# A change to a kernel

A Trainium2 kernel in raw Bass. Each change is traced through the code before it is run; then its result is given, and at the end why.

## The inputs

From the reference program:

~~~python
kernel_name = 'mk_perceiver_d1_seqx_r2_e246e9'
~~~

The reference program's inputs, by name, type and shape:

~~~text
x: float32 [8, 64, 512]
ctx_1024: float32 [8, 1601, 512]
L0_xattn_Wq: float32 [512, 512]
L0_xattn_bq: float32 [512]
L0_xattn_Wk: float32 [512, 512]
L0_xattn_bk: float32 [512]
L0_xattn_Wv: float32 [512, 512]
L0_xattn_bv: float32 [512]
L0_xattn_Wo: float32 [512, 512]
L0_xattn_bo: float32 [512]
L0_attn_Wk: float32 [512, 64]
L0_attn_Wv: float32 [512, 64]
L0_attn_Wq: float32 [8, 512, 64]
L0_attn_Wp: float32 [512, 512]
L0_attn_bp: float32 [512]
L0_ffn_rW: float32 [512, 8]
L0_ffn_rb: float32 [8]
L0_ffn_W1: float32 [8, 512, 2048]
L0_ffn_b1: float32 [8, 2048]
L0_ffn_W2: float32 [8, 2048, 512]
L0_ffn_b2: float32 [8, 512]
L0_ffn_sW1: float32 [2, 512, 2048]
L0_ffn_sb1: float32 [2, 2048]
L0_ffn_sW2: float32 [2, 2048, 512]
L0_ffn_sb2: float32 [2, 512]
~~~

## The kernel

This version passes the check below. Parts that the changes do not touch are left out, as marked.

~~~python
from contextlib import ExitStack
import concourse.bass as bass
from concourse import mybir
F32 = mybir.dt.float32
F32R = mybir.dt.float32r
BF16 = mybir.dt.bfloat16
U32 = mybir.dt.uint32
I32 = mybir.dt.int32
ALU = mybir.AluOpType
ACT = mybir.ActivationFunctionType
AX = mybir.AxisListType
P = 128
D = 512
NB = 8
# ... lines 15 to 20 left out
XSCALE = float(32) ** -0.5
ASCALE = float(512) ** -0.5
NE = 8
# ... lines 24 to 26 left out
NCH = PER * NB
VR = 3
NR = 8
NBLK = 15
NSH = 16
NSLOT = NCH + 2 * NSH + 1
ROUTE = NCH + 15
# ... lines 34 to 82 left out
def tile(slot, d):
    return next((t for t in range(4) if slot_of(t, d) == slot), None)
def norm(l, t):
    return t if l == 0 else 4 + 2 * t + l - 1
# ... lines 87 to 99 left out
def build(nc, x, ctx0, ctx1, ctx2, ctx3, ctx4, ctx5, wq, bq, wk, bk, wv, bv, wo, bo, ak, av, aq, ap_, abp, rw, rb,
# ... lines 101 to 103 left out
    with st:
        def sb(name, shape, dt=F32):
            return st.enter_context(nc.sbuf_tensor(name, shape, dt))
        bank = [st.enter_context(nc.psum_tensor(f"bank{i}", [P, 512], F32)) for i in range(4)]
        po = st.enter_context(nc.psum_tensor("po", [P, 2048], F32))
        bank += [po[:, 512 * i:512 * i + 512] for i in range(4)]
        ident = sb("ident", [P, P])
# ... lines 111 to 113 left out
        xres = sb("xres", [P, 4, D])
        xn = sb("xn", [P, 4, D])
        xT = sb("xT", [P, 4, D])
        stats = sb("stats", [P, 4, 6])
        mv = sb("mv", [P, 4, 2])
        sd = sb("sd", [P, 4])
        rstd = sb("rstd", [P, 4])
        bqt = sb("bqt", [P, 4])
        bqs = sb("bqs", [P, 4])
        bkt = sb("bkt", [P, 4])
        bvt = sb("bvt", [P, 4, 64])
        bot = sb("bot", [P, D])
        bpt = sb("bpt", [P, D])
# ... lines 127 to 133 stand in the diff
        identb = sb("identb", [P, P], BF16)
        b2t = sb("b2t", [10, D])
        akt = sb("akt", [P, 4, 128])
        avt = sb("avt", [P, 4, 128])
        xa = sb("xa", [P, D])
        xaT = sb("xaT", [P, 4, P])
        sm = sb("sm", [P, D])
# ... lines 141 to 144 left out
        Q2 = oT = xa
# ... lines 146 to 149 left out
        tidx = sb("tidx", [P, 4, 8], U32)
        tif = sb("tif", [P, 4, 8])
        pr = sb("pr", [P, 4, 4])
# ... lines 153 to 156 left out
        cnt = sb("cnt", [P, 8])
        nbk = sb("nbk", [P, 2, 8])
        ends = sb("ends", [P, 3, 8])
        base = sb("base", [P, 8])
# ... lines 161 to 173 stand in the diff
        wT = pT[0:10, :]
        b1r = K2[:, :, :].rearrange("p a k -> p (a k)")[:, 0:16 * NBLK].rearrange("p (k j) -> p k j", j=16)
        part1 = ExitStack()
        def sb1(name, shape, dt=F32):
            return part1.enter_context(nc.sbuf_tensor(name, shape, dt))
        wkh = sb1("wkh", [P, 4, D], F32R)
        wkl = sb1("wkl", [P, 4, D], F32R)
        wvh = sb1("wvh", [P, 4, D], F32R)
        wvl = sb1("wvl", [P, 4, D], F32R)
# ... lines 183 to 199 left out
        dacc = xn[:, :, :].rearrange("p (a c) n -> p a (c n)", a=2)
        cU = xT[:, 0, :].rearrange("p (a g q) -> p a g q", a=2, g=4)
        rden = xT[:, 1, 0:256]
        lows = xT[:, 1, 256:512].rearrange("p (g q) -> p g q", g=4)
        cT = xT[:, 2, :].rearrange("p (g q) -> p g q", g=4)
        ring = [sb(f"ring{i}", [P, 2048]) for i in range(3)]
        wsh = [sb("wsh0", [P, 2048], F32R)]
        wsl = [sb("wsl0", [P, 2048], F32R)]
        wsh.append(sb("wsh1", [P, 2048], F32R))
        wsl.append(sb("wsl1", [P, 2048], F32R))
# ... lines 210 to 218 stand in the diff
        ring += [sb(f"ring{i}", [P, 2048]) for i in range(5, 8)]
        xBh = sb("xBh", [P, 4, 256], F32R)
        xBl = sb("xBl", [P, 4, 256], F32R)
        xh, xl = (xAh, xBh), (xAl, xBl)
        hg = hr
        hTh = hh[:, :, :].rearrange("p a (b k) -> p (a b) k", b=4)
# ... lines 225 to 248 stand in the diff
        b1_in = [st.enter_context(nc.semaphore(f"b1_{k}_in")) for k in range(NBLK)]
        pj = [bank[0], bank[1]]
        uses = projections()
        use = {u: n for n, u in enumerate(uses)}
        scb = (bank[2], bank[3])
        three = ((0, 0), (0, 1), (1, 0))
        def unit_shared(s_, kind):
            return 2 * (s_ // 2) + kind
        def unit_routed(k, q, kind):
            return 32 + 8 * k + 4 * kind + q
        def unit_split(m):
            return m if m < 32 else unit_routed(*divmod(m - 32, 4), 1)
        def slot(n):
# ... lines 262 to 270 stand in the diff
            return bass.AP(tensor=va, offset=2 * D * (n % VR) + 32, ap=[[2 * D * VR, kn], [480, 2], [64, 8], [1, 32]])
        def v_read(n, kn):
            return pj[use["v", n] % 2][0:kn, :].rearrange("p (x e d) -> p e x d", x=8, e=2)
        def s_part(n, kn, l):
# ... lines 275 to 285 left out
        def sync(e):
            def load_ctx(i):
                n = width(i)
                e.dma_start(ctxt[:, 0:4 * n], ctxs[i % NPT][i // NPT]).then_inc(s["ctx_in"], 16)
            e.dma_start(wkt, wk).then_inc(s["wk_in"], 16)
            load_ctx(0)
            e.dma_start(bkt[:], bk).then_inc(s["bk_in"], 16)
            e.dma_start(xres[:], x).then_inc(s["x_in"], 16)
            e.dma_start(wvt[:], wv).then_inc(s["wv_in"], 16)
            e.dma_start(wqt[:], wq).then_inc(s["wq_in"], 16)
# ... lines 296 to 301 stand in the diff
            load_ctx(2)
            e.wait_ge(s["q_pe"], 4)
            e.dma_start(wot[:], wo).then_inc(s["wo_in"], 16)
            for n in range(NCH):
                for i in range(3, NPART):
                    if first(i - 2) - 2 == n:
                        e.wait_ge(s["cl_pool"], i - 1)
                        load_ctx(i)
                t = tile(n, 0)
                if t is not None:
                    e.wait_ge(s["wo_pe"], t + 1)
                    e.dma_start(wqt[:], aq).then_inc(s["aq_in"], 16)
                t = tile(n, 3)
                if t is not None:
                    e.wait_ge(s["q2_pe"], t + 1)
                    e.dma_start(wqt[:], ap_).then_inc(s["ap_in"], 16)
                t = tile(n, 11)
# ... lines 319 to 324 stand in the diff
                e.dma_start(ring[slot(n)][:], (w1, w2)[kind][8 + e_, q]).then_inc(ring_in[slot(n)], 16)
            def wait_slot(n):
                m = n - NR
                if m < 32:
                    e.wait_ge(s["wl_dve"], m + 1)
                else:
                    k, r = divmod(m - 32, 8)
                    kind, q = divmod(r, 4)
                    if kind == 0:
                        e.wait_ge(s["ru_pe"], 4 * k + q + 1)
                    else:
                        e.wait_ge(s["wl_dve"], 32 + 4 * k + q + 1)
            e.wait_ge(s["k_pe"], 4 * NPART)
            e.wait_ge(s["v_pe"], NCH)
            for n in range(3):
                load_shared(n)
            e.wait_ge(s["s_pe"], 2 * NCH)
            for n in range(3, 5):
                load_shared(n)
            e.wait_ge(s["p_pe"], NCH)
# ... lines 345 to 351 stand in the diff
                if n == 16:
                    e.wait_ge(s["q2_pe"], 4)
                    e.dma_start(wqt[:], ap_).then_inc(s["ap_in"], 16)
                wait_slot(n)
                load_shared(n)
            e.wait_ge(s["rt_dve"], RT_INT)
            blocks = e.value_load(kint[0:1, 15:16], min_val=0, max_val=NBLK)
            def load_block(k):
                ex = e.value_load(kint[0:1, k:k + 1], min_val=0, max_val=7)
                e.dma_start(b1r[:, k, :], b1[ex]).then_inc(b1_in[k], 16)
                for kind in (0, 1):
                    for q in range(4):
                        n = unit_routed(k, q, kind)
                        wait_slot(n)
                        e.dma_start(ring[slot(n)][:], (w1, w2)[kind][ex, q]).then_inc(ring_in[slot(n)], 16)
# ... lines 367 to 371 left out
            for t in range(4):
                e.wait_ge(s["sum_dve"], t + 1)
                e.dma_start(out[t], xres[:, t, :]).then_inc(s["out_in"], 16)
            e.wait_ge(s["out_in"], 64)
        def pool(e):
            e.memset(ident[:], 0.0).then_inc(s["const_pool"], 1)
            e.wait_ge(s["const_pool"], 1)
            e.affine_select(out=ident[:], in_=ident[:], compare_op=ALU.not_equal, fill=1.0, base=0,
                            pattern=[[-1, P]], channel_multiplier=1).then_inc(s["const_pool"], 1)
            e.wait_ge(s["const_pool"], 2)
            e.memset(mask[:], 0.0).then_inc(s["mask_pool"], 1)
            e.wait_ge(s["mask_pool"], 1)
            e.affine_select(out=mask[0:64, :], in_=mask[0:64, :], compare_op=ALU.is_ge, fill=-1e30, base=0,
                            pattern=[[-1, 64]], channel_multiplier=1).then_inc(s["mask_pool"], 1)
            e.wait_ge(s["mask_pool"], 2)
            e.affine_select(out=mask[64:128, :], in_=mask[64:128, :], compare_op=ALU.is_ge, fill=-1e30, base=0,
                            pattern=[[-1, 64]], channel_multiplier=1).then_inc(s["mask_pool"], 1)
            e.wait_ge(s["mask_pool"], 3)
            e.memset(ones[:], 1.0).then_inc(s["iota_pool"], 1)
            e.wait_ge(s["iota_pool"], 1)
            e.memset(tri[:], 1.0).then_inc(s["iota_pool"], 1)
            e.wait_ge(s["iota_pool"], 2)
            e.affine_select(out=tri[:], in_=tri[:], compare_op=ALU.is_ge, fill=0.0, base=-1, pattern=[[1, P]],
                            channel_multiplier=-1).then_inc(s["iota_pool"], 1)
            e.wait_ge(s["iota_pool"], 3)
            e.iota(iotai[:, 0:P], pattern=[[1, P]], base=0, channel_multiplier=0).then_inc(s["iota_pool"], 1)
            e.wait_ge(s["iota_pool"], 4)
# ... lines 399 to 404 stand in the diff
            e.wait_ge(s["qz_pool"], 2)
            e.memset(sel[:], 0.0).then_inc(s["sel_pool"], 1)
            for h in range(4):
                e.wait_ge(s["sel_pool"], h + 1)
                e.memset(sel[:, h, 32 * h:32 * h + 32], 1.0).then_inc(s["sel_pool"], 1)
            def context_lo(i):
                src, hi, lo = ctx_views(i)
                e.wait_ge(s["ch_act"], i + 1)
                e.tensor_tensor(lo, src, hi.bitcast(F32), ALU.subtract).then_inc(s["cl_pool"], 1)
            def sums(n):
                kn, w, y = chunk(n)[2], n % 2, (n // PER) % 2
                e.wait_ge(s["sl_dve"], n + 1)
                if n:
                    e.wait_ge(s["da_pool"], n)
                if n % PER == 0:
                    if n >= 2 * PER:
                        e.wait_ge(s["d_pe"], n // PER - 1)
                    else:
                        e.wait_ge(s["q_pe"], 4)
                    e.tensor_copy(dacc[0:kn, y, :], tt[0:kn, w, :]).then_inc(s["da_pool"], 1)
                else:
                    e.tensor_tensor(dacc[0:kn, y, :], dacc[0:kn, y, :], tt[0:kn, w, :],
                                    ALU.add).then_inc(s["da_pool"], 1)
            def biased(t):
                e.wait_ge(s["xa_dve"], 2 * t + 1)
                e.tensor_tensor(xres[:, t, :], xres[:, t, :], bpt[:], ALU.add).then_inc(s["bp_pool"], 1)
            e.memset(K2[:], 0.0).then_inc(s["k2_pool"], 1)
            context_lo(1)
            for n in range(NCH):
                for i in range(2, NPART):
                    if first(i - 1) - 2 == n:
                        context_lo(i)
                sums(n)
# ... lines 438 to 461 stand in the diff
                    e.matmul(dst[:, 0:P], identb[:], identb[:], start=True, stop=True, skip_group_check=True)
            def take(*what):
                u = use[what]
# ... lines 465 to 467 left out
            def keys(i, g):
# ... lines 469 to 471 left out
                if g == 0:
                    e.wait_ge(s["ch_act"], i + 1)
                    if i:
                        e.wait_ge(s["cl_pool"], i)
# ... lines 476 to 482 left out
                m.then_inc(s["k_pe"], 1)
# ... lines 484 to 645 left out
            def shared_down(s_):
                p, r = divmod(s_, NSH)
                un = unit_shared(s_, 1)
                if s_ % 2 == 0:
                    e.wait_ge(s["wl_dve"], un + 1)
                e.wait_ge(s["hd_dve"], 2 * s_ + 2)
                if s_ == 0:
                    e.wait_ge(s["out_dve"], 8 * NB)
                for i in range(2):
                    for t in range(2):
                        c0 = 256 * i + P * t
                        for k_, (h_, w_) in enumerate(((hh, wsh), (hh, wsl), (hl, wsh))):
                            m = e.matmul(bank[4 + 2 * p + t][:], h_[:, s_ % 4, c0:c0 + P],
                                         w_[un % 3][:, 512 * (2 * (s_ % 2) + i):512 * (2 * (s_ % 2) + i) + 512],
                                         start=(r == 0 and i == 0 and k_ == 0), stop=(r == NSH - 1 and i == 1 and k_ == 2))
                m.then_inc(s["dn_pe"], 1)
            def positions():
                e.wait_ge(s["rt_dve"], RT_SEL8)
                e.wait_ge(s["proj_read"], len(uses))
                for t in range(4):
                    for t_ in range(t + 1):
                        e.matmul(bank[0][:, 8 * t:8 * t + 8], (tri if t_ == t else ones)[:], sel8[:, t_, :],
                                 start=(t_ == 0), stop=(t_ == t))
                for t_ in range(4):
                    m = e.matmul(bank[0][:, 32:40], ones[:], sel8[:, t_, :], start=(t_ == 0), stop=(t_ == 3))
                m.then_inc(s["pos_pe"], 1)
            def turn_weights():
                e.wait_ge(s["rt_dve"], RT_W)
# ... lines 674 to 710 stand in the diff
                    output(tile(n, 0))
                if tile(n, 2) is not None:
                    turn_rows(tile(n, 2))
                if tile(n, 3) is not None:
                    self_queries(tile(n, 3))
                if tile(n, 4) is not None:
                    self_keys(tile(n, 4))
                if tile(n, 5) is not None:
                    self_scores(tile(n, 5))
                if tile(n, 8) is not None:
                    turn_attention(tile(n, 8))
                if tile(n, 9) is not None:
# ... lines 723 to 745 left out
                if NCH <= n < NCH + 2 * NSH:
                    shared_up(n - NCH)
                if n == ROUTE + 1:
# ... lines 749 to 757 stand in the diff
                e.wait_ge(s["y_dve"], t + 1)
                e.matmul(bank[4 + t][:], wT[:, P * t:P * t + P], b2t[:], start=True, stop=True, skip_group_check=True)
            e.wait_ge(s["rt_dve"], RT_INT)
            blocks = e.value_load(kint[0:1, 15:16], min_val=0, max_val=NBLK)
            def routed(k):
# ... lines 763 to 776 stand in the diff
                    for jj in range(4):
                        for c in range(4):
                            m = e.matmul(bank[q % 2][:, P * jj:P * jj + P],
# ... lines 780 to 785 stand in the diff
                    e.wait_ge(s["ge_act"], 2 * NSH)
                for q in range(4):
                    r_ = 32 + 4 * k + q
                    e.wait_ge(s["rh_dve"], 2 * (4 * k + q) + 2)
                    e.wait_ge(s["wl_dve"], r_ + 1)
                    for jj in range(4):
                        j = 4 * q + jj
                        for x_, (h_, w_) in enumerate(((hTh, wsh), (hTh, wsl), (hTl, wsh))):
# ... lines 794 to 807 stand in the diff
                routed(k)
            for k in range(NE, NBLK):
                with e.If(blocks > k):
                    routed(k)
            e.drain().then_inc(s["end_pe"], 1)
        def act(e):
            def context_hi(i):
                src, hi, lo = ctx_views(i)
                e.wait_ge(s["ctx_in"], 16 * (i + 1))
                if i == 0:
                    e.wait_ge(s["pad_dve"], 4)
                if i >= 2:
                    e.wait_ge(s["k_pe"], 4 * (i - 2) + 4)
                    e.wait_ge(s["v_pe"], first(i - 2) + chunks_of(i - 2))
                e.copy(hi, src).then_inc(s["ch_act"], 1)
            def keys_hi(i, g):
                u, n = i % 2, width(i)
                e.wait_ge(s["k_pe"], 4 * i + g + 1)
                if i == 0 and g == 0:
                    e.wait_ge(s["bk_in"], 16)
                if i >= 2 and g == 0:
                    e.wait_ge(s["s_pe"], 2 * (first(i - 2) + chunks_of(i - 2)))
# ... lines 830 to 901 left out
            for g in range(4):
                e.wait_ge(s["q_pe"], g + 1)
                e.activation(qc[:, g, :], bank[(6, 7, 2, 3)[g]][:], ACT.Identity, bias=bqs[:, g:g + 1],
                             scale=XSCALE).then_inc(s["q_act"], 1)
            for h in range(4):
                queries_hi(0, h)
            for n in range(NSLOT):
# ... lines 909 to 911 left out
                if n < NCH:
# ... lines 913 to 915 left out
                    for hb in range(2):
                        e.wait_ge(s["s_pe"], 2 * n + hb + 1)
                        e.activation(tt[0:kn, w, 512 * hb:512 * hb + 512], scb[hb][0:kn, :], ACT.Relu,
                                     scale=-1.0).then_inc(s["t_act"], 1)
# ... lines 920 to 938 left out
                for half in range(2):
                    t = tile(n, 5 + half)
                    if t is not None:
# ... lines 942 to 945 left out
                        m.then_inc(s["exp_act"], 1)
# ... lines 947 to 952 left out
                if NCH <= n < NCH + 2 * NSH:
# ... lines 954 to 958 left out
                    elif n - NCH + 2 < 32:
                        weights_hi(n - NCH + 2)
                if n == ROUTE:
                    e.wait_ge(s["rt_dve"], RT_DIFF)
                    e.activation(pr[:, :, 1], pr[:, :, 0], ACT.Exp).then_inc(s["gap_act"], 1)
# ... lines 964 to 972 stand in the diff
            def routed(k):
                y = k % 2
                for q in range(4):
# ... lines 976 to 979 left out
                    if n >= 2:
                        e.wait_ge(s["rh_dve"], 2 * (n - 2) + 2)
                    if q == 0:
                        e.wait_ge(b1_in[k], 16)
                    for jj in range(4):
                        j = 4 * q + jj
                        m = e.activation(hg[:, q % 2, P * jj:P * jj + P], bank[q % 2][:, P * jj:P * jj + P], ACT.Gelu,
                                         bias=b1r[:, k, j:j + 1])
# ... lines 988 to 1003 stand in the diff
                with e.If(blocks > k):
                    routed(k)
        def wait_weights(e, m):
# ... lines 1007 to 1013 left out
        def vector(e):
            def keys_lo(i, g):
                u, n = i % 2, width(i)
                e.wait_ge(s["kh_act"], 4 * i + g + 1)
                e.scalar_tensor_tensor(kl[:, u, g, 0:n], pj[use["k", i, g] % 2][:, 0:n], bkt[:, g:g + 1],
                                       kh[:, u, g, 0:n].bitcast(F32), ALU.add,
                                       ALU.subtract).then_inc(s["proj_read"], 1)
            def values_lo(n):
                kn = chunk(n)[2]
                e.wait_ge(s["vh_act"], n + 1)
                e.tensor_tensor(v_lo(n, kn), v_read(n, kn), v_hi(n, kn).bitcast(F32), ALU.subtract).then_inc(s["proj_read"], 1)
            def queries_lo(b, h):
                r = slice(32 * h, 32 * h + 32)
                e.wait_ge(s["qh_act"], 4 * b + h + 1)
                e.tensor_tensor(qbl[r, b % 2, :, 64 * h:64 * h + 64], qc[r, :, 64 * b:64 * b + 64],
                                qbh[r, b % 2, :, 64 * h:64 * h + 64].bitcast(F32),
                                ALU.subtract).then_inc(s["ql_dve"], 1)
            def weights(n, hb):
                kn, w, r = chunk(n)[2], n % 2, slice(512 * hb, 512 * hb + 512)
                e.wait_ge(s["ex_act"], n + 1)
                e.scalar_tensor_tensor(tt[0:kn, w, r], scb[hb][0:kn, :], 0.0, tt[0:kn, w, r], ALU.max,
                                       ALU.add).then_inc(s["f_dve"], 1)
            def weights_hi(n):
                kn = chunk(n)[2]
                e.wait_ge(s["f_dve"], 2 * n + 2)
                if n >= 2:
                    e.wait_ge(s["p_pe"], n - 1)
                e.tensor_copy(s_part(n, kn, 0), t_read(n, kn)).then_inc(s["sh_dve"], 1)
            def weights_lo(n):
                kn = chunk(n)[2]
                e.wait_ge(s["sh_dve"], n + 1)
                e.tensor_tensor(s_part(n, kn, 1), t_read(n, kn), s_part(n, kn, 0).bitcast(F32),
                                ALU.subtract).then_inc(s["sl_dve"], 1)
            def stats_of(l, t):
                e.bn_stats(stats[:, t, :], xres[:, t, :]).then_inc(s["bn_dve"], 1)
                e.wait_ge(s["bn_dve"], 2 * norm(l, t) + 1)
# ... lines 1050 to 1055 stand in the diff
                e.wait_ge(s["xt_pe"], t + 1)
                e.tensor_copy(xT[:, :, t * P:(t + 1) * P],
                              src[:].rearrange("p (c k) -> p c k", c=4)).then_inc(s["xt_dve"], 1)
            def rows_turned(t):
                e.wait_ge(s["xa_pe"], t + 1)
                e.tensor_copy(pT, pj[use["turn", t] % 2][:]).then_inc(s["proj_read"], 1)
            def self_queries(t):
                e.wait_ge(s["q2_pe"], t + 1)
                e.tensor_copy(Q2[:].rearrange("p (b h t) -> p b h t", b=2, h=4),
                              pj[use["q", t] % 2][:].rearrange("p (h b t) -> p b h t", b=2, h=4)).then_inc(s["proj_read"], 1)
            def self_keys(t):
                src = pj[use["kv", t] % 2]
                e.wait_ge(s["kv_pe"], t + 1)
                if t == 0:
                    e.wait_ge(s["k2_pool"], 1)
# ... lines 1071 to 1073 left out
            def masked(t):
                if t == 0:
                    e.wait_ge(s["mask_pool"], 3)
                e.wait_ge(s["s2_pe"], t + 1)
                e.scalar_tensor_tensor(smv, pj[use["sc", t] % 2][:].rearrange("p (a s) -> p a s", s=64), ASCALE,
                                       mask[:].unsqueeze(1).to_broadcast([P, 8, 64]), ALU.mult,
                                       ALU.add).then_inc(s["proj_read"], 1)
# ... lines 1081 to 1100 left out
            def self_output(t):
                e.wait_ge(s["pr_pe"], t + 1)
                e.wait_ge(s["bp_pool"], t + 1)
                e.tensor_tensor(xres[:, t, :], pj[use["pr", t] % 2][:], xres[:, t, :],
                                ALU.add).then_inc(s["proj_read"], 1)
            def third_turned(t):
                e.wait_ge(s["t3_pe"], t + 1)
                e.tensor_copy(pT, pj[use["t3", t] % 2][:]).then_inc(s["proj_read"], 1)
            def split_lo(t):
                c = slice(P * (t % 2), P * (t % 2) + P)
                e.wait_ge(s["xh_act"], t + 1)
                e.tensor_tensor(xl[t // 2][:, :, c], xaT[:], xh[t // 2][:, :, c].bitcast(F32),
                                ALU.subtract).then_inc(s["xl_dve"], 1)
            def gated(t):
                e.wait_ge(s["gate_pe"], t + 1)
                e.tensor_tensor(gates[:, t, :], pj[use["g", t] % 2][:, 0:8], rbt[:], ALU.add).then_inc(s["proj_read"], 1)
            def weights_split(m):
                e.wait_ge(s["wh_act"], m + 1)
                e.tensor_tensor(wsl[m % 3][:], ring[slot(unit_split(m))][:], wsh[m % 3][:].bitcast(F32),
                                ALU.subtract).then_inc(s["wl_dve"], 1)
            def hidden(s_):
                e.wait_ge(s["ge_act"], s_ + 1)
                if s_ >= 4:
                    e.wait_ge(s["dn_pe"], s_ - 3)
                elif s_ == 0:
                    e.wait_ge(s["p_pe"], NCH)
                e.tensor_copy(hh[:, s_ % 4, :], hr[:, s_ % 2, :]).then_inc(s["hd_dve"], 1)
                e.wait_ge(s["hd_dve"], 2 * s_ + 1)
                e.tensor_tensor(hl[:, s_ % 4, :], hr[:, s_ % 2, :], hh[:, s_ % 4, :].bitcast(F32),
# ... lines 1130 to 1136 stand in the diff
                y = b % 2
                if b >= 2:
                    e.wait_ge(s["cr_dve"], 12 * (b - 2) + 12)
                for h in range(4):
                    r = slice(32 * h, 32 * h + 32)
                    if part == 0:
                        e.wait_ge(s["out_act"], 4 * b + h + 1)
                        e.tensor_tensor(cU[r, y, :, :], gathered_rows(h, 0, False), lows[r, :, :],
                                        ALU.add).then_inc(s["out_dve"], 1)
                    else:
                        e.wait_ge(s["out_dve"], 8 * b + h + 1)
                        e.tensor_tensor(cU[r, y, :, :], gathered_rows(h, 1, False), cU[r, y, :, :],
                                        ALU.add).then_inc(s["out_dve"], 1)
            def denominators(b):
                e.wait_ge(s["d_pe"], b + 1)
# ... lines 1152 to 1154 left out
            def normalised(b, g):
# ... lines 1156 to 1161 left out
                if b >= 2:
                    e.wait_ge(s["wo_pe"], b // 2)
                e.tensor_tensor(cU[:, y, g, :], cU[:, y, g, :], rd, ALU.mult).then_inc(s["cr_dve"], 1)
                e.wait_ge(s["cr_dve"], 12 * b + 3 * g + 2)
                e.tensor_tensor(cT[:, g, 64 * y:64 * y + 64], cU[:, y, g, :], bvt[:, g, :],
                                ALU.add).then_inc(s["cr_dve"], 1)
            def output(t):
                e.wait_ge(s["wo_pe"], t + 1)
                e.tensor_tensor(xres[:, t, :], pj[use["w", t] % 2][:], xres[:, t, :],
                                ALU.add).then_inc(s["proj_read"], 1)
            for t_ in (cxh, cxl):
# ... lines 1173 to 1181 stand in the diff
            for c in range(2):
                e.wait_ge(s["wkh_act"], c + 1)
                e.tensor_tensor(wkl[:, 2 * c:2 * c + 2, :], wkt[:, 2 * c:2 * c + 2, :],
                                wkh[:, 2 * c:2 * c + 2, :].bitcast(F32), ALU.subtract).then_inc(s["wkl_dve"], 1)
            src, hi, lo = ctx_views(0)
            e.wait_ge(s["ch_act"], 1)
            e.tensor_tensor(lo, src, hi.bitcast(F32), ALU.subtract).then_inc(s["cl_dve"], 1)
            e.wait_ge(s["x_in"], 16)
# ... lines 1190 to 1197 left out
            e.tensor_tensor(wvl[:], wvt[:], wvh[:].bitcast(F32), ALU.subtract).then_inc(s["wvl_dve"], 1)
# ... lines 1199 to 1204 left out
            e.wait_ge(s["small_in"], 176)
# ... lines 1206 to 1211 left out
            def step(instruction):
                instruction.then_inc(s["rt_dve"], 1)
                count[0] += 1
                e.wait_ge(s["rt_dve"], count[0])
# ... lines 1216 to 1237 left out
            def block_starts():
                e.wait_ge(s["pos_pe"], 1)
# ... lines 1240 to 1245 left out
                for n_, d in enumerate((1, 2, 4)):
                    step(e.tensor_copy(ends[:, n_, 0:d], src[:, 0:d]))
                    step(e.tensor_tensor(ends[:, n_, d:8], src[:, d:8], src[:, 0:8 - d], ALU.add))
                    src = ends[:, n_, :]
                end = ends[:, 2, :]
                step(e.tensor_tensor(kcmp[:], kio[:], end.unsqueeze(1).to_broadcast([P, 15, 8]), ALU.is_ge))
                step(e.tensor_reduce(kexp[:, 0:15], kcmp[:], AX.X, ALU.add))
                step(e.tensor_scalar(kexp[:, 0:15], kexp[:, 0:15], 7.0, None, ALU.min))
                step(e.tensor_copy(kexp[:, 15:16], end[:, 7:8]))
                step(e.tensor_copy(kint[:], kexp[:]))
                step(e.tensor_tensor(base[:], end, nbk[:, 1, :], ALU.subtract))
                step(e.scalar_tensor_tensor(gsl[:], base[:].unsqueeze(1).to_broadcast([P, 4, 8]), 128.0,
# ... lines 1258 to 1294 stand in the diff
                    values_lo(n + 1)
                t = tile(n, 0)
                if t is not None:
                    if t == 0:
# ... lines 1299 to 1302 left out
                if tile(n, 1) is not None:
                    rows(1, tile(n, 1))
                if tile(n, 2) is not None:
                    rows_turned(tile(n, 2))
                if tile(n, 3) is not None:
# ... lines 1308 to 1350 left out
                if 0 < b < NB and h < 4:
# ... lines 1352 to 1354 left out
                if NCH <= n < NCH + 2 * NSH:
# ... lines 1356 to 1360 left out
                if n == ROUTE:
                    experts_chosen()
                if n == ROUTE + 1:
# ... lines 1364 to 1374 stand in the diff
            for t in range(2, 4):
                shared_sum(t)
            e.wait_ge(s["y_dve"], 4)
            blocks = e.value_load(kint[0:1, 15:16], min_val=0, max_val=NBLK)
            def routed(k):
                y = k % 2
                for q in range(4):
# ... lines 1382 to 1384 left out
                    e.wait_ge(s["rg_act"], n + 1)
                    if k:
                        e.wait_ge(s["rd_pe"], 4 * k)
                    hv = hg[:, q % 2, :].rearrange("p (j n) -> p j n", j=4)
                    e.tensor_copy(hTh[:, 4 * q:4 * q + 4, :], hv).then_inc(s["rh_dve"], 1)
# ... lines 1390 to 1404 stand in the diff
                with e.If(blocks > k):
                    routed(k)
            e.wait_ge(s["end_pe"], 1)
            for t in range(4):
                e.tensor_tensor(xres[:, t, :], bank[4 + t][:], xres[:, t, :], ALU.add).then_inc(s["sum_dve"], 1)
# ... lines 1410 to 1458 left out
~~~

## The check

Each version is built for the chip and then run in the instruction-level simulator with its race detector on. The run must end, and the outputs must be finite and agree with the reference within bounds. A version can fail by a data race, a semaphore race, a deadlock, NaN or inf, wrong values, a read of memory that it has not written, or a refusal by the build. The simulator fills memory that was never written with NaN and refuses most reads of bytes that still belong to an earlier tile.

## Change 1, to the kernel above

~~~diff
--- before.py
+++ after.py
@@ -127,7 +127,6 @@
         rbt = sb("rbt", [P, 8])
         rwt = sb("rwt", [P, 4, 8])
         b1s = sb("b1s", [P, 2, 16])
-        iota128 = sb("iota128", [P, P])
         kio = sb("kio", [P, 15, 8])
         tri = sb("tri", [P, P], BF16)
         ones = sb("ones", [P, P], BF16)
@@ -161,13 +160,15 @@
         gsl = sb("gsl", [P, 4, 8])
         gse = sb("gse", [P, 2, 4, 8])
         gs = sb("gs", [P, 2, 4])
-        gsk = sb("gsk", [P, 2, 2, 4])
+        gsi = sb("gsi", [P, 2, 4], U32)
+        pay = sb("pay", [P, 2, 4, 2])
+        zero = sb("zero", [P, 30])
+        toki = sb("toki", [P, 4], I32)
+        tab = sb("tab", [P, NBLK, 2])
+        tabi = sb("tabi", [P, NBLK], U32)
         kcmp = sb("kcmp", [P, 15, 8])
         kexp = sb("kexp", [P, 16])
         kint = sb("kint", [P, 16], I32)
-        wb = sb("wb", [P, 2, 4, 3], BF16)
-        wk_ = sb("wk_", [P, 3, 2, 4])
-        wcol = sb("wcol", [P, 2])
         xAh = sb("xAh", [P, 4, 256], F32R)
         xAl = sb("xAl", [P, 4, 256], F32R)
         iotai = xa[:, 0:256].bitcast(I32)
@@ -210,9 +211,9 @@
         ring += [sb(f"ring{i}", [P, 2048]) for i in range(3, 5)]
         hh = sb("hh", [P, 4, D], F32R)
         hl = sb("hl", [P, 4, D], F32R)
-        GT = sb("GT", [P, 2, 4, P], F32R)
-        G = sb("G", [P, 2, 4, P], BF16)
-        spare = sb("spare", [P, 840])
+        GT = sb("GT", [P, 2, D], F32R)
+        xr = sb("xr", [P, 2, D])
+        iota512 = sb("iota512", [P, D])
         hr = sb("hr", [P, 2, D])
         wsh.append(sb("wsh2", [P, 2048], F32R))
         wsl.append(sb("wsl2", [P, 2048], F32R))
@@ -225,24 +226,20 @@
         hTl = hl[:, :, :].rearrange("p a (b k) -> p (a b) k", b=4)
         yh = xAh[:, :, :].rearrange("p (a b) k -> p a (b k)", a=2)
         yl = xAl[:, :, :].rearrange("p (a b) k -> p a (b k)", a=2)
-        GA = xT[:, 0, :].rearrange("p (t k) -> p t k", t=4)
-        GB = xT[:, 1, :].rearrange("p (t k) -> p t k", t=4)
         xg = xT[:, 2:4, :].rearrange("p a (t k) -> p a t k", t=4)
-        xb0 = (bot[:].bitcast(BF16), bpt[:].bitcast(BF16))
-        xb12 = xn[:, :, :].bitcast(BF16)
-        xb = [[xb0[t // 2][:, D * (t % 2):D * (t % 2) + D] for t in range(4)],
-              [xb12[:, t, 0:D] for t in range(4)], [xb12[:, t, D:2 * D] for t in range(4)]]
-        rest = avt[:, :, :].rearrange("p c n -> p (c n)")
+        iotaw = xT[:, 0, :].bitcast(I32)
+        xrows = nc.dram_tensor("xrows", (4 * P, D), F32, kind="Internal").ap()
+        table = nc.dram_tensor("table", (NBLK * P, 2), F32, kind="Internal").ap()
         names = (
-            "wk_in wv_in wq_in wo_in aq_in ap_in x_in bk_in small_in ctx_in out_in "
-            "k_pe v_pe s_pe p_pe d_pe wo_pe xt_pe q_pe xa_pe q2_pe kv_pe s2_pe pt_pe o_pe pr_pe t3_pe gate_pe pos_pe wt_pe ga_pe gt_pe gc_pe "
+            "wk_in wv_in wq_in wo_in aq_in ap_in x_in bk_in small_in ctx_in rows_in zero_in table_in tab_in even_in odd_in out_in "
+            "k_pe v_pe s_pe p_pe d_pe wo_pe xt_pe q_pe xa_pe q2_pe kv_pe s2_pe pt_pe o_pe pr_pe t3_pe gate_pe pos_pe wt_pe tg_pe "
             "hu_pe dn_pe ru_pe rd_pe sc_pe end_pe "
             "wkh_act wvh_act ch_act kh_act t_act vh_act ln_act ex_act qh_act out_act rstd_act xt_act q_act "
-            "exp_act xh_act gap_act wT_act ge_act wh_act gw_act rg_act yh_act "
+            "exp_act xh_act gap_act wT_act ge_act wh_act rg_act yh_act "
             "pad_dve eps_dve iota_dve idb_dve wkl_dve wvl_dve cl_dve bqs_dve xr_dve proj_read f_dve sh_dve sl_dve "
             "ql_dve out_dve cr_dve bn_dve xn_dve xa_dve xt_dve sm_dve nrm_dve xl_dve rt_dve hd_dve "
-            "wl_dve xg_dve wc_dve y_dve rh_dve yl_dve sum_dve "
-            "const_pool mask_pool iota_pool qz_pool sel_pool cl_pool da_pool k2_pool bp_pool xn_pool xb_pool"
+            "zero_dve wide_dve wl_dve xg_dve gt_dve y_dve rh_dve yl_dve sum_dve "
+            "const_pool mask_pool iota_pool qz_pool sel_pool cl_pool da_pool k2_pool bp_pool wide_pool"
         ).split()
         s = {n: st.enter_context(nc.semaphore(n)) for n in names}
         ring_in = [st.enter_context(nc.semaphore(f"ring{i}_in")) for i in range(NR)]
@@ -262,9 +259,7 @@
             return n % NR
         def ring_value(n):
             return 16 * (n // NR + 1)
-        RT_DIFF, RT_SEL8, RT_W, RT_INT, RT_POS, RT_ALL, RT_BLOCK = 9, 13, 20, 36, 38, 40, 12
-        def g_value(k):
-            return RT_ALL + RT_BLOCK * (k + 1)
+        RT_DIFF, RT_SEL8, RT_W, RT_INT, RT_POS, RT_PAY, RT_TAB = 9, 13, 20, 36, 38, 44, 45
         def v_hi(n, kn):
             return bass.AP(tensor=va, offset=2 * D * (n % VR), ap=[[2 * D * VR, kn], [544, 2], [64, 8], [1, 32]])
         def v_lo(n, kn):
@@ -296,6 +291,11 @@
             for dst, src in ((bqt[:], bq), (bvt[:], bv), (bot[:], bo), (bpt[:], abp), (rbt[:], rb), (rwt[:], rw),
                              (b1s[:, 0, :], b1[8]), (b1s[:, 1, :], b1[9]), (b2t[:], b2), (akt[:], ak), (avt[:], av)):
                 e.dma_start(dst, src).then_inc(s["small_in"], 16)
+            def store_rows(t):
+                e.wait_ge(s["xa_dve"], 2 * t + 2)
+                e.dma_start(xrows[P * t:P * t + P, :], xa[:]).then_inc(s["rows_in"], 16)
+            e.wait_ge(s["zero_dve"], 1)
+            e.dma_start(table.rearrange("(p k) c -> p (k c)", p=P), zero[:]).then_inc(s["zero_in"], 16)
             e.wait_ge(s["cl_dve"], 1)
             load_ctx(1)
             e.wait_ge(s["cl_pool"], 1)
@@ -319,6 +319,8 @@
                 if t is not None:
                     e.wait_ge(s["pr_pe"], t + 1)
                     e.dma_start(wot[:], wo).then_inc(s["wo_in"], 16)
+                if tile(n, 12) is not None:
+                    store_rows(tile(n, 12))
             def load_shared(n):
                 e_, r = divmod(n % 16, 8)
                 q, kind = divmod(r, 2)
@@ -345,7 +347,10 @@
             e.wait_ge(s["da_pool"], NCH)
             for n in range(5, 8):
                 load_shared(n)
+            store_rows(2)
             for n in range(8, 32):
+                if n == 23:
+                    store_rows(3)
                 if n == 13:
                     e.wait_ge(s["wo_pe"], 4)
                     e.dma_start(wqt[:], aq).then_inc(s["aq_in"], 16)
@@ -399,6 +404,8 @@
             e.iota(iotai[:, P:P + 120], pattern=[[1, 15], [0, 8]], base=0,
                    channel_multiplier=0).then_inc(s["iota_pool"], 1)
             e.wait_ge(s["iota_pool"], 5)
+            e.iota(toki[:], pattern=[[P, 4]], base=0, channel_multiplier=1).then_inc(s["iota_pool"], 1)
+            e.wait_ge(s["iota_pool"], 6)
             e.memset(qbh[:].bitcast(F32), 0.0).then_inc(s["qz_pool"], 1)
             e.wait_ge(s["qz_pool"], 1)
             e.memset(qbl[:].bitcast(F32), 0.0).then_inc(s["qz_pool"], 1)
@@ -438,24 +445,32 @@
                 t = tile(n, 3)
                 if t is not None and t < 3:
                     biased(t)
-            def split_rows(t):
-                e.wait_ge(s["rstd_act"], 2 * norm(2, t) + 2)
-                e.tensor_scalar(xn[:, t, :], xres[:, t, :], mv[:, t, 0:1], rstd[:, t:t + 1], ALU.subtract,
-                                ALU.mult).then_inc(s["xn_pool"], 1)
-                e.wait_ge(s["xn_pool"], t + 1)
-                e.tensor_copy(xb[0][t], xn[:, t, :]).then_inc(s["xb_pool"], 1)
-                e.wait_ge(s["xb_pool"], 4 * t + 1)
-                e.tensor_tensor(rest, xn[:, t, :], xb[0][t], ALU.subtract).then_inc(s["xb_pool"], 1)
-                e.wait_ge(s["xb_pool"], 4 * t + 2)
-                e.tensor_copy(xb[1][t], rest).then_inc(s["xb_pool"], 1)
-                e.wait_ge(s["xb_pool"], 4 * t + 3)
-                e.tensor_tensor(xb[2][t], rest, xb[1][t], ALU.subtract).then_inc(s["xb_pool"], 1)
-                e.wait_ge(s["xb_pool"], 4 * t + 4)
             biased(3)
-            e.wait_ge(s["d_pe"], NB)
-            e.wait_ge(s["kv_pe"], 4)
-            for t in range(4):
-                split_rows(t)
+            e.wait_ge(s["wo_pe"], 4)
+            e.iota(iotaw, pattern=[[1, D]], base=0, channel_multiplier=0).then_inc(s["wide_pool"], 1)
+            e.wait_ge(s["rt_dve"], RT_PAY)
+            e.wait_ge(s["zero_in"], 16)
+            for n_ in range(2):
+                for t in range(4):
+                    e.indirect_dma_start(table, bass.IndirectOffsetOnAxis(ap=gsi[:, n_, t:t + 1], axis=0),
+                                         pay[:, n_, t, :], None).then_inc(s["table_in"], 16)
+            e.wait_ge(s["table_in"], 128)
+            e.dma_start(tab[:], table.rearrange("(k p) c -> p k c", p=P)).then_inc(s["tab_in"], 16)
+            blocks = e.value_load(kint[0:1, 15:16], min_val=0, max_val=NBLK)
+            def fetch(k):
+                if k == 0:
+                    e.wait_ge(s["rt_dve"], RT_TAB)
+                    e.wait_ge(s["rows_in"], 64)
+                    e.wait_ge(s["pr_pe"], 4)
+                elif k >= 2:
+                    e.wait_ge(s["tg_pe"], k - 1)
+                e.indirect_dma_start(xr[:, k % 2, :], None, xrows,
+                                     bass.IndirectOffsetOnAxis(ap=tabi[:, k:k + 1], axis=0)).then_inc(s[("even_in", "odd_in")[k % 2]], 16)
+            for k in range(NE):
+                fetch(k)
+            for k in range(NE, NBLK):
+                with e.If(blocks > k):
+                    fetch(k)
         def pe(e):
             def warm(n, dst):
                 for _ in range(n):
@@ -674,37 +689,17 @@
                 for t in range(4):
                     m = e.transpose(bank[1][0:10, 128 * t:128 * t + 128], wts[:, t, :], ident[:])
                 m.then_inc(s["wt_pe"], 1)
-            def gather(k):
-                y = k % 2
-                e.wait_ge(s["rt_dve"], g_value(k))
+            def turn_fetched(k):
+                e.wait_ge(s[("even_in", "odd_in")[k % 2]], 16 * (k // 2) + 16)
                 if k == 0:
-                    e.wait_ge(s["xb_pool"], 16)
                     e.wait_ge(s["wT_act"], 1)
                 elif k == 1:
-                    e.wait_ge(s["wc_dve"], 1)
+                    e.wait_ge(s["ge_act"], 2 * NSH)
                 else:
                     e.wait_ge(s["xg_dve"], k)
                 for c in range(4):
-                    for t in range(4):
-                        for s_ in range(3):
-                            m = e.matmul(bank[3 if k else 1][:, P * c:P * c + P], xb[s_][t][:, P * c:P * c + P], G[:, y, t, :],
-                                         start=(t == 0 and s_ == 0), stop=(t == 3 and s_ == 2))
-                m.then_inc(s["ga_pe"], 1)
-            def turn_gather(k):
-                y = k % 2
-                ba, bb = (bank[1], bank[1]) if k == 0 else (bank[1], bank[0])
-                if k == 0:
-                    e.wait_ge(s["xg_dve"], 1)
-                else:
-                    e.wait_ge(s["rg_act"], 4 * k)
-                for t in range(4):
-                    m = e.matmul(ba[:, P * t:P * t + P], G[:, y, t, :], identb[:], start=True, stop=True)
-                m.then_inc(s["gt_pe"], 1)
-                if k == 0:
-                    e.wait_ge(s["gw_act"], 1)
-                for t in range(4):
-                    m = e.matmul(bb[:, 0:3], G[:, y, t, :], wb[:, y, t, :], start=(t == 0), stop=(t == 3))
-                m.then_inc(s["gc_pe"], 1)
+                    m = e.transpose(bank[3 if k else 1][:, P * c:P * c + P], xr[:, k % 2, P * c:P * c + P], ident[:])
+                m.then_inc(s["tg_pe"], 1)
             for n in range(NSLOT):
                 early, late = key_groups(n)
                 if tile(n, 0) is not None:
@@ -749,9 +744,8 @@
                     positions()
                 if n == ROUTE + 3:
                     turn_weights()
-                if n == ROUTE + 6:
-                    gather(0)
-                    turn_gather(0)
+                if n == ROUTE + 11:
+                    turn_fetched(0)
                 if n > NCH:
                     shared_down(n - NCH - 1)
             for t in range(4):
@@ -763,14 +757,10 @@
                 y = k % 2
                 for q in range(4):
                     un = unit_routed(k, q, 0)
-                    if q >= 2:
+                    if 4 * k + q >= 2:
                         e.wait_ge(s["rg_act"], 4 * k + q - 1)
-                    elif k == 0:
-                        e.wait_ge(s["wc_dve"], 1)
-                    elif q == 0:
-                        e.wait_ge(s["wc_dve"], k + 1)
                     else:
-                        e.wait_ge(s["gw_act"], k + 1)
+                        e.wait_ge(s["rt_dve"], RT_POS)
                     e.wait_ge(ring_in[slot(un)], ring_value(un))
                     if q == 0:
                         e.wait_ge(s["xg_dve"], k + 1)
@@ -780,6 +770,8 @@
                                          ring[slot(un)][:, 512 * c + P * jj:512 * c + P * jj + P], xg[:, y, c, :],
                                          start=(c == 0), stop=(c == 3))
                     m.then_inc(s["ru_pe"], 1)
+                if k + 1 < NBLK:
+                    turn_fetched(k + 1)
                 if k:
                     e.wait_ge(s["yl_dve"], k)
                 else:
@@ -794,14 +786,11 @@
                             m = e.matmul(bank[2][:], h_[:, j, :], w_[r_ % 3][:, 512 * jj:512 * jj + 512],
                                          start=(j == 0 and x_ == 0), stop=(j == 15 and x_ == 2))
                     m.then_inc(s["rd_pe"], 1)
-                if k + 1 < NBLK:
-                    gather(k + 1)
-                    turn_gather(k + 1)
                 e.wait_ge(s["yl_dve"], k + 1)
-                e.wait_ge(s["gw_act"], k + 1)
+                e.wait_ge(s["gt_dve"], k + 1)
                 for t in range(4):
                     for x_, y_ in enumerate((yh, yl)):
-                        m = e.matmul(bank[4 + t][:], GT[:, y, t, :], y_[:, y, :], start=False, stop=True,
+                        m = e.matmul(bank[4 + t][:], GT[:, y, P * t:P * t + P], y_[:, y, :], start=False, stop=True,
                                      skip_group_check=True)
                 m.then_inc(s["sc_pe"], 1)
             for k in range(NE):
@@ -964,9 +953,6 @@
                 if n == ROUTE + 3:
                     e.wait_ge(s["wt_pe"], 1)
                     e.copy(wT, bank[1][0:10, :]).then_inc(s["wT_act"], 1)
-                if n == ROUTE + 6:
-                    e.wait_ge(s["gt_pe"], 1)
-                    e.copy(GT[:, 0, :, :], bank[1][:].rearrange("p (c k) -> p c k", c=4)).then_inc(s["gw_act"], 1)
             e.wait_ge(s["y_dve"], 4)
             e.wait_ge(s["rt_dve"], RT_INT)
             blocks = e.value_load(kint[0:1, 15:16], min_val=0, max_val=NBLK)
@@ -988,16 +974,11 @@
                     m.then_inc(s["rg_act"], 1)
                 weights_hi(32 + 4 * k + 3)
                 e.wait_ge(s["rd_pe"], 4 * k + 4)
-                e.wait_ge(s["wc_dve"], k + 1)
-                if k >= 2:
+                if k == 0:
+                    e.wait_ge(s["tab_in"], 16)
+                elif k >= 2:
                     e.wait_ge(s["sc_pe"], k - 1)
-                e.activation(yh[:, y, :], bank[2][:], ACT.Identity, scale=wcol[:, y:y + 1]).then_inc(s["yh_act"], 1)
-                if k + 1 < NBLK:
-                    e.wait_ge(s["gt_pe"], k + 2)
-                    if k >= 1:
-                        e.wait_ge(s["sc_pe"], k)
-                    e.copy(GT[:, 1 - y, :, :],
-                           bank[1][:].rearrange("p (c k) -> p c k", c=4)).then_inc(s["gw_act"], 1)
+                e.activation(yh[:, y, :], bank[2][:], ACT.Identity, scale=tab[:, k, 1:2]).then_inc(s["yh_act"], 1)
             for k in range(NE):
                 routed(k)
             for k in range(NE, NBLK):
@@ -1050,6 +1031,8 @@
                 e.bn_aggr(mv[:, t, :], stats[:, t, :]).then_inc(s["bn_dve"], 1)
             def rows(l, t):
                 e.wait_ge(s["rstd_act"], 2 * norm(l, t) + 2)
+                if l == 1 and t:
+                    e.wait_ge(s["rows_in"], 16 * t)
                 e.tensor_scalar(xa[:] if l else xn[:, t, :], xres[:, t, :], mv[:, t, 0:1], rstd[:, t:t + 1],
                                 ALU.subtract, ALU.mult).then_inc(s["xa_dve" if l else "xn_dve"], 1)
             def turned(t, src):
@@ -1130,7 +1113,6 @@
                                 ALU.subtract).then_inc(s["hd_dve"], 1)
             def shared_sum(t):
                 e.wait_ge(s["dn_pe"], NSH * (t // 2) + NSH)
-                e.wait_ge(s["xb_pool"], 4 * t + 4)
                 e.scalar_tensor_tensor(xres[:, t, :], bank[4 + t][:], 0.5, xres[:, t, :], ALU.mult,
                                        ALU.add).then_inc(s["y_dve"], 1)
             def batch_out(b, part):
@@ -1173,9 +1155,9 @@
                 for u in range(2):
                     e.memset(t_[:, u, :, 321:322].bitcast(F32), 0.0).then_inc(s["pad_dve"], 1)
             e.memset(epsb[:], EPS).then_inc(s["eps_dve"], 1)
-            e.wait_ge(s["iota_pool"], 5)
+            e.wait_ge(s["iota_pool"], 6)
             e.tensor_copy(iota8[:], iotai[:, 0:8]).then_inc(s["iota_dve"], 1)
-            e.tensor_copy(iota128[:], iotai[:, 0:P]).then_inc(s["iota_dve"], 1)
+            e.memset(zero[:], 0.0).then_inc(s["zero_dve"], 1)
             e.tensor_copy(kio[:], iotai[:, P:P + 120].rearrange("p (k e) -> p k e", e=8)).then_inc(s["iota_dve"], 1)
             e.wait_ge(s["const_pool"], 2)
             e.tensor_copy(identb[:], ident[:]).then_inc(s["idb_dve"], 1)
@@ -1258,37 +1240,29 @@
                                             bank[0][:, 0:32].rearrange("p (t e) -> p t e", t=4), ALU.mult, ALU.add))
                 step(e.tensor_tensor(gse[:], oh[:], gsl[:].unsqueeze(1).to_broadcast([P, 2, 4, 8]), ALU.mult))
                 step(e.tensor_reduce(gs[:], gse[:], AX.X, ALU.add))
-            def build_G(k):
+            def placed():
+                step(e.tensor_copy(gsi[:], gs[:]))
+                step(e.tensor_copy(pay[:, :, :, 0], toki[:].unsqueeze(1).to_broadcast([P, 2, 4])))
+                for n_ in range(2):
+                    step(e.tensor_copy(pay[:, n_, :, 1], pr[:, :, 2 + n_]))
+            def listed():
+                e.wait_ge(s["tab_in"], 16)
+                step(e.tensor_copy(tabi[:], tab[:, :, 0]))
+                e.wait_ge(s["wide_pool"], 1)
+                e.wait_ge(s["pr_pe"], 4)
+                e.tensor_copy(iota512[:], iotaw).then_inc(s["wide_dve"], 1)
+                e.wait_ge(s["wide_dve"], 1)
+            def selection(k):
+                if k >= 2:
+                    e.wait_ge(s["sc_pe"], k - 1)
+                e.tensor_scalar(GT[:, k % 2, :], iota512[:], tab[:, k, 0:1], None, ALU.is_equal).then_inc(s["gt_dve"], 1)
+            def fetched(k):
                 y = k % 2
-                if k >= 2:
-                    e.wait_ge(s["gc_pe"], k - 1)
-                step(e.tensor_scalar(gsk[:, y, :, :], gs[:], -128.0 * k, None, ALU.add))
-                io = iota128[:].unsqueeze(1).to_broadcast([P, 4, P])
-                for n_, X in ((0, GA), (1, GB)):
-                    step(e.tensor_tensor(X, io, gsk[:, y, n_, :].unsqueeze(2).to_broadcast([P, 4, P]), ALU.is_equal))
-                step(e.tensor_tensor(G[:, y, :, :], GA, GB, ALU.add))
-                a_, b_, c_ = wk_[:, 0, :, :], wk_[:, 1, :, :], wk_[:, 2, 0, :]
-                step(e.tensor_scalar(a_, gsk[:, y, :, :], 0.0, None, ALU.is_ge))
-                step(e.scalar_tensor_tensor(b_, gsk[:, y, :, :], 128.0, a_, ALU.is_lt, ALU.mult))
-                step(e.tensor_tensor(a_, b_, pr[:, :, 2:4].rearrange("p t n -> p n t"), ALU.mult))
-                step(e.tensor_tensor(c_, wk_[:, 0, 0, :], wk_[:, 0, 1, :], ALU.add))
-                step(e.tensor_copy(wb[:, y, :, 0], c_))
-                step(e.tensor_tensor(c_, c_, wb[:, y, :, 0], ALU.subtract))
-                step(e.tensor_copy(wb[:, y, :, 1], c_))
-                step(e.tensor_tensor(wb[:, y, :, 2], c_, wb[:, y, :, 1], ALU.subtract))
-            def gathered(k):
-                y = k % 2
-                e.wait_ge(s["ga_pe"], k + 1)
+                e.wait_ge(s["tg_pe"], k + 1)
                 if k >= 2:
                     e.wait_ge(s["ru_pe"], 4 * (k - 2) + 4)
-                e.tensor_copy(xg[:, y, :, :], bank[3 if k else 1][:].rearrange("p (c k) -> p c k", c=4)).then_inc(s["xg_dve"], 1)
-            def gate_column(k):
-                y = k % 2
-                bb = bank[0] if k else bank[1]
-                e.wait_ge(s["gc_pe"], k + 1)
-                if k >= 2:
-                    e.wait_ge(s["sc_pe"], k - 1)
-                e.tensor_reduce(wcol[:, y:y + 1], bb[:, 0:3], AX.X, ALU.add).then_inc(s["wc_dve"], 1)
+                e.tensor_copy(xg[:, y, :, :],
+                              bank[3 if k else 1][:].rearrange("p (c k) -> p c k", c=4)).then_inc(s["xg_dve"], 1)
             for n in range(NSLOT):
                 early, late = key_groups(n)
                 if 1 <= n < NCH - 1:
@@ -1364,11 +1338,13 @@
                     expert_weights()
                 if n == ROUTE + 2:
                     block_starts()
-                if n == ROUTE + 4:
-                    build_G(0)
-                if n == ROUTE + 6:
-                    gathered(0)
-                    gate_column(0)
+                if n == ROUTE + 3:
+                    placed()
+                if n == ROUTE + 8:
+                    listed()
+                    selection(0)
+                if n == ROUTE + 11:
+                    fetched(0)
                 if n == NCH + NSH + 2:
                     for t in range(2):
                         shared_sum(t)
@@ -1390,15 +1366,14 @@
                     e.wait_ge(s["rh_dve"], 2 * n + 1)
                     e.tensor_tensor(hTl[:, 4 * q:4 * q + 4, :], hv, hTh[:, 4 * q:4 * q + 4, :].bitcast(F32),
                                     ALU.subtract).then_inc(s["rh_dve"], 1)
-                    if q == 1 and k + 1 < NBLK:
-                        build_G(k + 1)
+                    if q == 0 and k + 1 < NBLK:
+                        selection(k + 1)
+                    if q == 3 and k + 1 < NBLK:
+                        fetched(k + 1)
                 weights_split(32 + 4 * k + 3)
                 e.wait_ge(s["yh_act"], k + 1)
-                e.scalar_tensor_tensor(yl[:, y, :], bank[2][:], wcol[:, y:y + 1], yh[:, y, :].bitcast(F32), ALU.mult,
+                e.scalar_tensor_tensor(yl[:, y, :], bank[2][:], tab[:, k, 1:2], yh[:, y, :].bitcast(F32), ALU.mult,
                                        ALU.subtract).then_inc(s["yl_dve"], 1)
-                if k + 1 < NBLK:
-                    gathered(k + 1)
-                    gate_column(k + 1)
             for k in range(NE):
                 routed(k)
             for k in range(NE, NBLK):
~~~

### Trace

1. Hunks in order.
- `iota128` goes. `gsk`, `wb`, `wk_`, `wcol` go; `gsi`, `pay`, `zero`, `toki`, `tab`, `tabi` come.
- `GT` is reshaped to [P, 2, D]; `G` and `spare` give way to `xr` and `iota512`.
- `GA`, `GB`, `xb`, `rest` go; `iotaw` sits on `xT[:, 0, :]`; DRAM `xrows` and `table` are new. The semaphore list changes.
- The RT constants become `RT_PAY = 44`, `RT_TAB = 45`.
- Sync: `store_rows(t)`, the zeroing of `table`, stores 2 and 3 among the shared loads.
- - Pool: two more iotas; `split_rows` gives way to scatter, table load and `fetch(k)`.
- PE: `gather`/`turn_gather` become `turn_fetched`; the waits of the up product change; the call moves before the down product.
- ACT: no `GT` copies; scale from `tab`.
- DVE: `rows` waits on `rows_in`; `shared_sum` loses its `xb_pool` wait; `placed`, `listed`, `selection`, `fetched` replace `build_G`, `gathered`, `gate_column`.

2. Space. From `G` + `spare` = 2048 + 3360 = 5408 bytes to `xr` + `iota512` = 4096 + 2048 = 6144 bytes is +736. The small tensors lose 512 + 64 + 48 + 96 + 8 = 728 and gain 32 + 64 + 120 + 16 + 120 + 60 = 412. The net is about +420 bytes per partition. The total cannot be formed, since the lines that allocate much of the first part are left out. How the shifted tensors overlay that part cannot be seen either.

3. `iota_dve` now gets two increments, because the middle one became `zero_dve`. Does a reader want three? No printed line waits on `iota_dve`; the lines that might are left out, so this stays open and carries no weight.

4. Step counts. `RT_INT` = 36 is the copy to `kint`; `base` is 37, `gsl` 38 (`RT_POS`), `gse` 39, `gs` 40. In `placed()`: `gsi` 41, `pay` tokens 42, weights 43 and 44, which is `RT_PAY`. In `listed()`: `tabi` 45, which is `RT_TAB`. All agree.

5. Rows in `xa`. Sync waits `xa_dve` ≥ 2t + 2, that is after `rows(2, t)`. `xa` is also `Q2` and `oT`, but for one tile those precede `rows(2, t)`. The next writer is `rows(1, t+1)`, which waits `rows_in` ≥ 16(t+1). For t = 0 that is 16, for t = 2 it is 48. Could store 2 hang? Sync reaches it after `da_pool` = NCH and units 5 to 7, which need no slot wait, and then needs `xa_dve` 6 from tile 2, which depends on nothing sync issues later in the printed code. Store 3 comes with units up to 22 already issued. Tile 3 must be finished before `ROUTE` = NCH + 15, where ACT has asked for about unit 17, so no cycle shows. `slot_of` itself is left out.

6. Table. Sync zeroes 128 × 30 floats; Pool waits `zero_in` 16 and `rt_dve` 44, then scatters 8 DMAs, and waits `table_in` 128 = 8 × 16 before loading `tab`. The Trainium skill says that the full completion count means the data has landed, and 128 is the full sum of the eight, so the load is ordered. Rows are distinct, because each assignment has its own position. Untouched slots hold token 0 and weight 0: `xrows[0]` is finite and the output is scaled by 0.

7. `GT[p, tok]` is 1 where `iota512` equals the token of slot p. As the stationary operand, its product with `yh`/`yl` sends slots to tokens 128t to 128t+127, the wanted shape. `selection(k)` for k ≥ 2 waits `sc_pe` k − 1, the last reader of that half.

8. PSUM. `turn_fetched(0)` writes bank 1 after `wT_act` 1, the last read by ACT. Up q = 0 of block 0 waits `xg_dve` 1, so q = 1 enters bank 1 after `fetched(0)` has read it. Bank 0 waits `rt_dve` 38, its last read by `gsl`. Later, `rg_act` 4k + q − 1 frees `bank[q % 2]`: at k = 1, q = 0 it is 3, and index 2 was the previous user. Bank 3 for k = 1 waits `ge_act` 2·NSH, and for k ≥ 2 `xg_dve` k.

9. `xr` buffers. `fetch(k)` for k ≥ 2 waits `tg_pe` k − 1, which `turn_fetched(k − 2)` gives. PE waits 16·(k // 2) + 16 on the parity's semaphore: k = 0 even 16, k = 1 odd 16, k = 2 even 32, k = 8 even 80. Fetches 0 and 2 are separated by `tg_pe`, so one semaphore per parity is sound.

10. Who issues the fetch that each wait wants? Pool runs
`for k in range(NE): fetch(k)` for k = 0 to 7, then `with e.If(blocks > k): fetch(k)` for k = 8 to 14. PE runs `routed(k)` under the same conditions, but inside it stands `if k + 1 < NBLK: turn_fetched(k + 1)`, a build-time condition that is true for every k up to 13. So `routed(k)` asks for fetch k + 1, while Pool issues that only if blocks > k + 1.

11. Numbers. Take blocks = 12. Pool issues fetches 0 to 11, six even ones (0, 2, 4, 6, 8, 10), so `even_in` ends at 96. PE runs `routed(11)`, whose `turn_fetched(12)` waits `even_in` ≥ 16·6 + 16 = 112. No other instruction raises `even_in`. With blocks ≤ 8, `routed(7)` is unconditional and calls `turn_fetched(8)`, which waits `even_in` ≥ 80 while fetches 0, 2, 4, 6 give 64.

12. Does anything rescue it? Before the change, `gather(k + 1)` was fed by `build_G(k + 1)` inside DVE's own `routed(k)`, so the extra block was always made. DVE still calls `selection(k + 1)` and `fetched(k + 1)` there, but the latter waits `tg_pe` k + 2, also never reached. Only blocks = 15 escapes, since then k + 1 = 15 is not below `NBLK`. With 512 tokens and two picks there are 1024 assignments; 15 blocks of 128 hold 1920, so 896 padding slots over eight experts, 112 each on average. An ordinary routing gives about 12, and 15 is the maximum.

13. Consequence. PE stops in its last block before the down product: `rd_pe` stops, ACT stops at `rd_pe` 4k + 4, `end_pe` is never raised, and DVE and sync wait for ever.

14. The remainder. `shared_sum` lost its wait on Pool's reading of `xres`, but that Pool reader is gone. `iotaw` overwrites the first plane of `xT` after `wo_pe` 4, when `cU` has been used up. `iota512` waits `wide_pool` 1.

15. Weighing. The missing fetch for the block after the last is met on every schedule unless the data give exactly 15 blocks. The scatters and overlays hold only possible faults that the printed lines do not establish. The forecast is a hang on PE's wait for `even_in`/`odd_in` in the last executed block.

Verdict before the run: it deadlocks (chance of passing: 4 in 100).

### Result

The version deadlocked.

~~~text
DeadlockException: Deadlock detected!
simulate(): machine quiescent with 6 timeline(s) still parked — deadlock:
  The program has branches, so an instruction said to be still to come may never run.
  Core 0: PE is stuck at I-9733 (EventSemaphore, just before kernel.py:701): even_in (Sem114) is 80 and must be >= 96. PL I-17181 (DMACopy, kernel.py:467) would have added 16, but PL has gone past it and it hasn't run.
  Core 0: DVE is stuck at I-13491 (EventSemaphore, just before kernel.py:1264): tg_pe (Sem136) is 10 and must be >= 11. PE I-9737 (Matmult, kernel.py:701) would add 1, but comes 4 instructions after I-9733, where PE is stuck; 4 more instructions would add to it.
  Core 0: PL is stuck at I-18176 (EventSemaphore, just after kernel.py:467): barrier_Pool_Activation_PE_DVE_SP_gather (Sem96) is 0 and must be >= 4. SP I-18173 (Drain, just after kernel.py:379) would add 1, but comes 5 instructions after I-18152, where SP is stuck; 3 more instructions would add to it.
  Core 0: SP is stuck at I-18152 (DMACopy, kernel.py:379): sum_dve (Sem197) is 0 and must be >= 1. DVE I-13690 (TensorTensor, kernel.py:1384) would add 1, but comes 112 instructions after I-13491, where DVE is stuck; 3 more instructions would add to it.
  Core 0: ACT is stuck at I-16398 (TensorCopy, kernel.py:855): rd_pe (Sem140) is 36 and must be >= 37. PE I-9752 (Matmult, kernel.py:786) would add 1, but comes 17 instructions after I-9733, where PE is stuck; 23 more instructions would add to it.
~~~

## Trying a fix

Steps 10 and 11 found this fault. With `blocks` = 10, PE in `routed(9)` wants `even_in` 96 for `turn_fetched(10)`, but Pool's even fetches give 80; DVE's `tg_pe` 11 follows. Pool must issue one look-ahead block, which `tabi` already covers; guarding PE and DVE instead needs nested branches.

~~~diff
--- before.py
+++ after.py
@@ -467,9 +467,9 @@
                 e.indirect_dma_start(xr[:, k % 2, :], None, xrows,
                                      bass.IndirectOffsetOnAxis(ap=tabi[:, k:k + 1], axis=0)).then_inc(s[("even_in", "odd_in")[k % 2]], 16)
-            for k in range(NE):
+            for k in range(NE + 1):
                 fetch(k)
-            for k in range(NE, NBLK):
+            for k in range(NE, NBLK - 1):
                 with e.If(blocks > k):
-                    fetch(k)
+                    fetch(k + 1)
         def pe(e):
             def warm(n, dst):
~~~

Pool now issues fetches 0 to 10 for `blocks` = 10, so `even_in` reaches 96 and `tg_pe` 11. The extra fetch waits `tg_pe` 9, already due from block 8, and reads zeroed slots as token 0. Both ends of the range hold: fetch 8 is unconditional, and fetch 14 is the last. No memory is added. The remaining risk is a race or wrong value in the final blocks or the output, which the hang kept from being checked. Chance of passing: 88 in 100.

The patched version passed the check.

The run confirms that one look-ahead fetch in Pool ends the hang, and it found no further fault with this input; the patched version was not run on a chip. The patch cures the fault and keeps the look-ahead and the rest of the change. The only wait that it adds at run time is the extra fetch's own on `tg_pe`. Its price, unless `blocks` is 15, is one fetch of rows that no block uses. Guarding the look-ahead on PE and DVE was another place, which no run tested.

## Why change 1 failed

The rule is that a producer under a run-time branch must run whenever its consumer does. The build-time guard `if k + 1 < NBLK:` inside `routed(k)` puts the wait for block k + 1 under block k's branch, so the fetch belongs there too. Before the change, `build_G(k + 1)` stood in DVE's own `routed(k)`, under that same condition.

From the code, a chip would hang as well: no other increment can meet the wait. The Trainium skill's page on debugging hangs lists an unsatisfiable set of semaphore waits as a usual cause (not run).

The trace in hindsight. The forecast was right. Steps 10 and 11 decided it; their counts of 112 against 96 and 80 against 64 hold for their assumed block numbers, and the run is the same case with `blocks` = 10.

Step 13 is false in "ACT stops at `rd_pe` 4k + 4": with k = 9 that would be 40, while ACT was parked at 37, likely in `weights_hi(32 + 4 * k + 3)`, whose lines are left out.

Step 12's "about 12" was a guess; the message implies 10. Steps 2, 3 and 5 left doubts on left-out lines (space, the `iota_dve` count, `slot_of`). The patched version passes with those lines unchanged, which settles them for the check.

To carry over. When work for block k + 1 is asked for inside block k under a run-time condition, compare the conditions on every engine for the last executed block: the producer must run whenever the consumer's block k does.
